# A change to a kernel

A Trainium2 kernel in raw Bass. Each change is traced through the code before it is run; then its result is given, and at the end why.

## The inputs

From the reference program:

~~~python
kernel_name = 'mk_xattn_seq_d4_seqx_r8_c907c8'
~~~

The reference program's inputs, by name, type and shape:

~~~text
x: float32 [1, 1024, 128]
ctx_1024: float32 [1, 6404, 128]
itok_BxS2_4_31999: int32 [1, 6404]
ctxb_2048x64: float32 [1, 6404, 64]
mask_BxS_ff1: float32 [1, 1024]
mask_BxS2_ik0: int32 [1, 6404]
L0_xattn_Wq: float32 [128, 128]
L0_xattn_bq: float32 [128]
L0_xattn_Wk: float32 [128, 128]
L0_xattn_bk: float32 [128]
L0_xattn_Wv: float32 [128, 128]
L0_xattn_bv: float32 [128]
L0_xattn_Wg: float32 [256, 128]
L0_xattn_bg: float32 [128]
L1_xattn_ln1_g: float32 [128]
L1_xattn_ln1_b: float32 [128]
L1_xattn_ln2_g: float32 [128]
L1_xattn_ln2_b: float32 [128]
L1_xattn_ln3_g: float32 [128]
L1_xattn_ln3_b: float32 [128]
L1_xattn_Wq_s: float32 [128, 128]
L1_xattn_Wk_s: float32 [128, 128]
L1_xattn_Wv_s: float32 [128, 128]
L1_xattn_proj_s_w: float32 [128, 128]
L1_xattn_proj_s_b: float32 [128]
L1_xattn_Wq_c: float32 [128, 128]
L1_xattn_Wk_c: float32 [128, 128]
L1_xattn_Wv_c: float32 [128, 128]
L1_xattn_proj_c_w: float32 [128, 128]
L1_xattn_proj_c_b: float32 [128]
L1_xattn_w1: float32 [128, 512]
L1_xattn_b1: float32 [512]
L1_xattn_w2: float32 [512, 128]
L1_xattn_b2: float32 [128]
L2_xattn_Wq: float32 [128, 1024]
L2_xattn_bq: float32 [1024]
L2_xattn_Wk: float32 [128, 1024]
L2_xattn_bk: float32 [1024]
L2_xattn_Wv: float32 [128, 1024]
L2_xattn_bv: float32 [1024]
L2_xattn_Wo: float32 [1024, 128]
L2_xattn_bo: float32 [128]
L2_xattn_gamma: float32 [128]
L2_xattn_beta: float32 [128]
L3_xattn_A: float32 [64, 64]
L3_xattn_Bmat: float32 [128, 64]
L3_xattn_Cmat: float32 [64, 128]
L3_xattn_W_in: float32 [128, 128]
L3_xattn_b_in: float32 [128]
L3_xattn_W_qkv: float32 [384, 128]
L3_xattn_b_qkv: float32 [384]
L3_xattn_W_o: float32 [128, 128]
L3_xattn_b_o: float32 [128]
L3_xattn_W_prog: float32 [128, 64]
L3_xattn_b_prog: float32 [128]
L3_xattn_g1: float32 [128]
L3_xattn_beta1: float32 [128]
L3_xattn_g2: float32 [128]
L3_xattn_beta2: float32 [128]
~~~

## The kernel

This version passes the check below. Parts that the changes do not touch are left out, as marked.

~~~python
from contextlib import ExitStack
import concourse.bass as bass
from concourse import mybir
F32 = mybir.dt.float32
F32R = mybir.dt.float32r
I32 = mybir.dt.int32
ACT = mybir.ActivationFunctionType
ALU = mybir.AluOpType
AX = mybir.AxisListType
P = 128
D = 128
NQ = 1024
QT = NQ // P
HALF = NQ // 2
NK = 6404
KT = -(-NK // P)
KPAD = KT * P
FULL = NK // P
TAIL = NK - FULL * P
CHUNK = 512
# ... lines 21 to 25 left out
class Machine:
    def __init__(self, nc, ctx):
        self.nc, self.ctx, self.counts = nc, ctx, {}
        self.scores = [self.psum(f"scores{i}", [P, NQ]) for i in range(2)]
        self.work = [self.psum(f"work{i}", [P, CHUNK]) for i in range(2)]
# ... lines 31 to 37 left out
    def sb(self, name, shape, dt=F32, ctx=None):
        return (ctx or self.ctx).enter_context(self.nc.sbuf_tensor(name, shape, dt))
    def psum(self, name, shape):
        return self.ctx.enter_context(self.nc.psum_tensor(name, shape, F32))
    def sem(self, name):
        return self.ctx.enter_context(self.nc.semaphore(name))
    def shared(self, name, total):
        if name not in self.counts:
            self.counts[name] = [self.sem(name), 0]
        sem, before = self.counts[name]
        self.counts[name][1] += total
        return sem, before
def constants(m):
    nc = m.nc
    made = m.sem("constants_made")
    with nc.Block() as block:
        @block.gpsimd
        def _(pool):
            nc.gpsimd.memset(m.ident[:, :], 0.0).then_inc(made, 1)
            nc.gpsimd.memset(m.neg_ident[:, :], 0.0).then_inc(made, 1)
            nc.gpsimd.memset(m.ones[:, :], 1.0).then_inc(made, 1)
            pool.wait_ge(made, 3)
            for tile, value in ((m.ident, 1.0), (m.neg_ident, -1.0)):
                nc.gpsimd.affine_select(out=tile[:, :], in_=tile[:, :], compare_op=ALU.not_equal, fill=value,
                                        base=0, pattern=[[-1, P]], channel_multiplier=1).then_inc(made, 1)
            pool.wait_ge(made, 5)
def load_rows(m, tag, dram, rows, n, queue):
    full = n // P
    total = 16 * (len(chunks(full, 13)) + (n > full * P))
    loaded, count = m.shared("rows_loaded", total)
# ... lines 68 to 75 left out
def turn(m, tag, rows, out_t, n, gain=None, shift=None, dram=None):
# ... lines 77 to 81 left out
    with nc.Block() as block:
        @block.sync
        def _(sp):
            if dram is not None:
                loaded, count = load_rows(m, tag, dram, rows, n, sp)
                sp.wait_ge(loaded, count)
            sp.nop().then_inc(landed, 1)
        @block.tensor
        def _(pe):
            pe.wait_ge(landed, l0 + 1)
            for i, (a, w) in enumerate(parts):
                if i >= 2:
                    pe.wait_ge(copied, c0 + i - 1)
                for b, r in chunks(w, P):
                    last = nc.tensor.transpose(m.work[i % 2][:, b:b + r], rows[0:r, (a + b) // P, :],
                                               m.ident[0:r, 0:r])
                last.then_inc(turned, 1)
        @block.vector
        def _(dve):
            for i, (a, w) in enumerate(parts):
                dve.wait_ge(turned, t0 + i + 1)
                if gain is None:
                    nc.vector.tensor_copy(out_t[:, a:a + w], m.work[i % 2][:, 0:w]).then_inc(copied, 1)
                else:
                    nc.vector.tensor_scalar(out_t[:, a:a + w], m.work[i % 2][:, 0:w], gain, shift,
                                            ALU.mult, ALU.add).then_inc(copied, 1)
            dve.wait_ge(copied, c0 + len(parts))
# ... lines 109 to 113 left out
    (got, g0), (rooted, r0) = m.shared("stats", 2 + 2 * tiles), m.shared("stats_rooted", 1)
    (inverted, i0), (scaled, s0) = m.shared("stats_inverted", 1), m.shared("rows_scaled", tiles)
# ... lines 116 to 139 left out
            def _(act):
                act.wait_ge(got, g0 + 2 + 2 * tiles)
                nc.scalar.activation(root[:, :], mean_var[:, :, 1], ACT.Sqrt, bias=eps[:, :]).then_inc(rooted, 1)
                act.wait_ge(rooted, r0 + 1)
def load_columns(m, tag, pairs):
    nc = m.nc
    loaded, before = m.shared("small_loaded", 16 * len(pairs))
    with nc.Block() as block:
        @block.sync
        def _(sp):
            for dst, src in pairs:
                sp.dma_start(dst, src, allow_slow_non_contiguous=True).then_inc(loaded, 16)
            sp.wait_ge(loaded, before + 16 * len(pairs))
def column(v):
    return v.rearrange("(p a) -> p a", a=1)
def row(v):
    return v.rearrange("(a n) -> a n", a=1)
def gated_attention(m, w, scratch_ctx):
    nc = m.nc
    scale = float(D) ** -0.5
    with ExitStack() as ctx:
        sb = lambda name, shape, dt=F32: m.sb(name, shape, dt, ctx)
        wq, wk, wv = (sb(f"g_w{n}", [D, D]) for n in "qkv")
        wg = sb("g_wg", [D, 2, D])
        bq, bk = sb("g_bq", [D, 1]), sb("g_bk", [D, 1])
# ... lines 165 to 181 left out
        k_parts, q_parts = chunks(NK), chunks(NQ)
# ... lines 183 to 185 left out
        cleared, filled, rounded, freed, done = (m.sem(f"g_{s}") for s in
                                                 ("cleared", "filled", "rounded", "freed", "max_done"))
        with nc.Block() as block:
            @block.gpsimd
            def _(pool):
                nc.gpsimd.memset(k_a[:, NK:KPAD].bitcast(F32), 0.0).then_inc(cleared, 1)
                nc.gpsimd.memset(k_b[:, NK:KPAD].bitcast(F32), 0.0).then_inc(cleared, 1)
                nc.gpsimd.memset(first_row[:, :].bitcast(F32), 0.0).then_inc(cleared, 1)
                nc.gpsimd.memset(max_row[:, :].bitcast(F32), 0.0).then_inc(cleared, 1)
                pool.wait_ge(cleared, 4)
                nc.gpsimd.memset(first_row[0:1, :].bitcast(F32), 1.0).then_inc(cleared, 1)
                pool.wait_ge(cleared, 5)
# ... lines 198 to 234 left out
            def _(act):
                for i, (a, n) in enumerate(k_parts + q_parts):
                    act.wait_ge(filled, i + 1)
                    dst, bias = (k_a, bk) if i < nk else (q_a, bq)
                    nc.scalar.activation(dst[:, a:a + n], m.work[i % 2][:, 0:n], ACT.Identity,
                                         bias=bias[:, :]).then_inc(rounded, 1)
            @block.vector
            def _(dve):
                for i, (a, n) in enumerate(k_parts + q_parts):
                    dve.wait_ge(rounded, i + 1)
                    hi, lo, bias = (k_a, k_b, bk) if i < nk else (q_a, q_b, bq)
# ... lines 246 to 248 left out
                    nc.vector.scalar_tensor_tensor(out=lo[:, a:a + n], in0=m.work[i % 2][:, 0:n],
                                                   scalar=bias[:, :], in1=hi[:, a:a + n].bitcast(F32),
                                                   op0=ALU.add, op1=ALU.subtract).then_inc(freed, 1)
                u = nk + nq
                for t0, n in v_parts:
                    dve.wait_ge(filled, u + 1)
                    whole = min(n, FULL - t0)
# ... lines 256 to 262 left out
                    last.then_inc(freed, 1)
                    u += 1
                for j in range(QT):
                    for c, (a, n) in enumerate(k_parts):
                        dve.wait_ge(filled, u + 1)
                        nc.vector.reduce_max(part_max[:, j, c:c + 1], m.work[u % 2][:, 0:n], AX.X).then_inc(freed, 1)
                        u += 1
                    dve.wait_ge(freed, u)
                    nc.vector.reduce_max(query_max[:, j:j + 1], part_max[:, j, :], AX.X).then_inc(done, 1)
                dve.wait_ge(cleared, 5)
                for h, (a, n) in enumerate(q_parts):
                    dve.wait_ge(filled, u + 1)
                    nc.vector.tensor_copy(max_row[0:1, a:a + n], m.work[u % 2][0:1, 0:n]).then_inc(freed, 1)
                    u += 1
                dve.wait_ge(freed, u)
        scored, exped, added, out_copied = (m.sem(f"g_{s}") for s in ("scored", "exped", "added", "out_copied"))
        att_t, den = q_full, sb("g_den", [P, CHUNK])
        att_t = sb("g_att_t", [D, NQ])
        with nc.Block() as block:
            @block.tensor
            def _(pe):
# ... lines 284 to 295 left out
                def add(t):
# ... lines 297 to 305 left out
                    last.then_inc(added, 1)
# ... lines 307 to 312 left out
            def _(act):
                for t in range(KT):
                    act.wait_ge(scored, t + 1)
                    if t >= 3:
                        act.wait_ge(added, t - 2)
                    r = P if t < FULL else TAIL
                    nc.scalar.activation(probs[t % 3][0:r, :], m.scores[t % 2][0:r, :], ACT.Exp,
                                         scale=scale).then_inc(exped, 1)
            @block.vector
            def _(dve):
                dve.wait_ge(added, KT)
                for h in range(2):
                    nc.vector.tensor_copy(att_t[:, h * HALF:(h + 1) * HALF], m.sums[h][:, :]).then_inc(out_copied, 1)
                nc.vector.tensor_copy(den[0:64, :], m.work[0][0:64, :]).then_inc(out_copied, 1)
                dve.wait_ge(out_copied, 3)
        made, taken, link, gate_read, gate_exped = (m.sem(f"g_{s}") for s in
# ... lines 329 to 335 left out
        with nc.Block() as block:
            @block.tensor
            def _(pe):
# ... lines 339 to 341 left out
                for j in range(QT):
# ... lines 343 to 350 left out
                    nc.tensor.matmul(m.sums[j % 2][:, 0:D], q_full[:, q], wg[:, 0, :], start=True,
                                     stop=True).then_inc(made, 1)
            @block.vector
            def _(dve):
# ... lines 355 to 363 left out
                for j in range(QT):
                    dve.wait_ge(made, j + 1)
# ... lines 366 to 372 left out
                    nc.vector.tensor_tensor(gate[:, j, :], m.sums[j % 2][:, 0:D], gate[:, j, :],
                                            ALU.add).then_inc(taken, 1)
# ... lines 375 to 385 left out
            def _(act):
                act.wait_ge(gate_read, 1)
                nc.scalar.activation(gate[:, :, :], gate[:, :, :], ACT.Exp, scale=-1.0).then_inc(gate_exped, 1)
                act.wait_ge(gate_exped, 1)
class Heads:
    def __init__(self, tag, heads, d, keys, scale, causal=False, masked=False):
        self.tag, self.heads, self.d, self.keys, self.scale = tag, heads, d, keys, scale
        self.causal, self.masked = causal, masked
        self.wide = d == 64
        self.blocks = [0, 64] if self.wide else [0, 32, 64]
        self.max_at = 64 if self.wide else 96
        self.tiles = -(-keys // P)
        self.k_parts, self.q_parts = chunks(keys), chunks(NQ)
        self.v_parts = chunks(self.tiles, CHUNK // d if self.wide else 32)
        self.max_parts = [(j, c, a, n) for j in range(QT)
# ... lines 401 to 409 stand in the diff
        prep += [("row", i, a, n) for i, (a, n) in enumerate(self.q_parts)]
        self.prep_units = prep
    def rows(self, t):
        return min(P, self.keys - t * P)
    def first_query(self, t):
        return P * t if self.causal and t >= 2 else 0
    def last_chunk(self, j, c):
        return c == max(cc for jj, cc, _, _ in self.max_parts if jj == j)
def all_values(m, tag, dram, wv, key_t, v_all, keys):
# ... lines 419 to 421 left out
    made, taken, loaded = (m.sem(f"{tag}_v_{n}") for n in ("made", "taken", "loaded"))
    with nc.Block() as block:
        @block.sync
        def _(sp):
            sp.dma_start(wv[:, :], dram).then_inc(loaded, 16)
        @block.tensor
        def _(pe):
            pe.wait_ge(loaded, 16)
            for i, (a, n) in enumerate(parts):
                if i >= 2:
                    pe.wait_ge(taken, i)
                for t in range(a, a + n):
                    r = min(P, keys - t * P)
                    last = nc.tensor.matmul(m.work[i % 2][0:r, (t - a) * width:(t - a + 1) * width],
                                            key_t[:, t * P:t * P + r], wv[:, :], start=True, stop=True)
                last.then_inc(made, 1)
        @block.vector
        def _(dve):
            nc.vector.memset(v_all[:, tiles - 1, :], 0.0).then_inc(taken, 1)
            dve.wait_ge(taken, 1)
            for i, (a, n) in enumerate(parts):
                dve.wait_ge(made, i + 1)
                whole = min(n, keys // P - a)
                if whole:
                    last = nc.vector.tensor_copy(v_all[:, a:a + whole, :],
                                                 m.work[i % 2][:, 0:whole * width].rearrange("p (t w) -> p t w", w=width))
                if whole < n:
                    r = keys - (a + whole) * P
                    last = nc.vector.tensor_copy(v_all[0:r, a + whole, :],
# ... lines 451 to 459 stand in the diff
        k_s = [sb(f"k{i}", [P, keys_w], F32R) for i in range(2)]
        q_s = [sb(f"q{i}", [P, NQ], F32R) for i in range(2)]
        if s.wide:
            k2_s = [sb(f"k2{i}", [P, keys_w], F32R) for i in range(2)]
            q2_s = [sb(f"q2{i}", [P, NQ], F32R) for i in range(2)]
            qm_s = [sb(f"qm{i}", [P, NQ], F32R) for i in range(2)]
            passes = [(k_s, q_s), (k2_s, q2_s)]
            max_q, max_k, row_q = qm_s, k2_s, q2_s
            den_s = sb("den", [P, CHUNK])
            mask_int, mask_bias = sb("mask_int", [P, NT], I32), sb("mask_bias", [P, NT])
        else:
            passes = [(k_s, q_s)]
            max_q, max_k, row_q = q_s, k_s, q_s
# ... lines 473 to 484 stand in the diff
        query_max = sb("query_max", [P, QT])
        inv = sb("inv", [P, QT])
        sem = lambda name: m.sem(f"{tag}_{name}")
        cleared, mask_in, mask_done = sem("cleared"), sem("mask_in"), sem("mask_done")
        mask_zero, keys_in = sem("mask_zero"), sem("keys_in")
        staged, out_staged = ([sem(f"{n}staged{i}") for i in range(2)] for n in ("", "out_"))
        filled, rounded, freed = (sem(n) for n in ("filled", "rounded", "freed"))
        tile_max, max_done, inverted = sem("tile_max"), sem("max_done"), sem("inverted")
        scored, exped, added, acc_taken = (sem(n) for n in ("scored", "exped", "added", "acc_taken"))
        with nc.Block() as block:
            @block.gpsimd
            def _(pool):
                n = 0
                def put(value, ap):
                    nonlocal n
                    nc.gpsimd.memset(ap, value).then_inc(cleared, 1)
                    n += 1
                    pool.wait_ge(cleared, n)
                whole = s.keys // P
# ... lines 504 to 515 stand in the diff
                            put(1.0, wo_s[i][at:at + 1, D:D + 1])
                        put(1.0, k2_s[i][64:65, :].bitcast(F32))
                        put(1.0, qm_s[i][96:97, :].bitcast(F32))
# ... lines 519 to 533 stand in the diff
                    sp.wait_ge(mask_in, 16 * 8)
        if s.masked:
            with nc.Block() as block:
                @block.sync
                def _(sp):
                    whole = s.keys // P
                    sp.dma_start(mask_int[:, 0:whole], masks[0, 0:whole * P].rearrange("(t p) -> p t", p=P),
                                 allow_slow_non_contiguous=True).then_inc(keys_in, 16)
                    sp.dma_start(mask_int[0:s.rows(whole), whole:NT], column(masks[0, whole * P:s.keys]),
                                 allow_slow_non_contiguous=True).then_inc(keys_in, 16)
# ... lines 544 to 549 left out
                def _(dve):
                    for i, (a, n) in enumerate(chunks(s.keys, NQ)):
                        dve.wait_ge(mask_in, 16 * (i + 1))
                        for b in range(2):
                            last = nc.vector.tensor_scalar(k2_s[b][96:97, a:a + n], probs[i % 2][96:97, 0:n].bitcast(I32),
                                                           0.0, MASKED, ALU.is_equal, ALU.mult)
                        last.then_inc(mask_done, 1)
                    dve.wait_ge(keys_in, 32)
                    nc.vector.tensor_scalar(mask_bias[:, :], mask_int[:, :], 0.0, NEVER, ALU.is_equal,
                                            ALU.mult).then_inc(mask_done, 1)
# ... lines 560 to 568 stand in the diff
        U = len(s.out_units) + len(s.prep_units)
        UP = len(s.prep_units)
        first_out = len(s.out_units)
        def unit_base(h):
            return UP if isinstance(h, int) and h == 0 else 2 * UP + (h - 1) * U
        def step_units(h_is_first, has_next):
            units = ([] if h_is_first else s.out_units) + (s.prep_units if has_next is not None else [])
            slots = [[] for _ in range(NT)]
            for u, unit in enumerate(units):
# ... lines 578 to 584 left out
            with engine.Fori(0, (H - 2) // 2) as i:
                step(2 * i + 1, 1, False, i + 2)
                step(2 * i + 2, 0, False, i + 2)
            step(H - 1, 1, False, None)
            finish()
        with nc.Block() as block:
            @block.sync
# ... lines 592 to 605 stand in the diff
                                     w["Wo"][bass.ds(h * d, d), :]).then_inc(out_staged[par], 16)
                stage(0, 0)
# ... lines 608 to 618 stand in the diff
                with sp.Fori(0, (H - 4) // 2) as i:
                    step(2 * i + 1, 1, True)
                    step(2 * i + 2, 0, True)
                step(H - 3, 1, True)
                step(H - 2, 0, False)
                for par in range(2):
                    sp.wait_ge(staged[par], 16 * stage_dmas * (H // 2))
                    sp.wait_ge(out_staged[par], 16 * out_dmas * (H // 2))
            @block.tensor
            def _(pe):
                def fill(unit, base, u, par, h, nth=0):
                    kind, i, a, n = unit
                    bank = work[u % NW]
                    if u >= NW:
                        pe.wait_ge(freed, base + u - NW + 1)
                    if kind == "out":
                        if i == 0:
                            pe.wait_ge(out_staged[par], 16 * out_dmas * nth)
# ... lines 637 to 649 left out
                    elif kind == "k":
                        if i == 0:
                            pe.wait_ge(staged[par], 16 * stage_dmas * nth)
                        last = nc.tensor.matmul(bank[:, 0:n], wk_s[par][:, :], key_t[:, a:a + n], start=True, stop=True)
                    elif kind == "q":
                        last = nc.tensor.matmul(bank[:, 0:n], wq_s[par][:, :], query_t[:, a:a + n], start=True, stop=True)
                    elif kind == "v":
                        for t in range(a, a + n):
                            r = s.rows(t)
                            last = nc.tensor.matmul(bank[0:r, (t - a) * d:(t - a + 1) * d], key_t[:, t * P:t * P + r],
                                                    wv_s[par][:, :], start=True, stop=True)
# ... lines 661 to 667 stand in the diff
                        if edge:
                            last = nc.tensor.matmul(bank[:, n - P:n], m.ident[:, :], masks["later_key"][:, :],
                                                    start=False, stop=True)
                    else:
                        if i == 0:
                            pe.wait_ge(max_done, QT * (h + 1))
                        for c in range(4):
# ... lines 675 to 678 left out
                def score(h, par, t, half):
                    prev = prev_user(t, 2)
                    first = half == (1 if s.first_query(t) >= HALF else 0)
                    if first and not (isinstance(h, int) and h == 0 and prev < 0):
                        pe.wait_ge(exped, h * NT + prev + 1)
# ... lines 684 to 699 left out
                def add(h, par, t, part):
                    if part == 0:
                        pe.wait_ge(exped, h * NT + t + 1)
                        if t == 0 and not (isinstance(h, int) and h == 0):
                            pe.wait_ge(acc_taken, h)
                    if part < 2:
# ... lines 706 to 716 left out
                        else:
                            at = 64 * half + 32 * (t % 2)
                            last = nc.tensor.matmul(m.sums[0][at:at + 32, o], v_s[par][:, t, :], p,
                                                    start=(t < 2), stop=ends)
                    else:
                        for half in range(2):
                            at = 64 * half + 32 * (t % 2)
# ... lines 724 to 726 left out
                    if part == (2 if s.wide else 1):
                        last.then_inc(added, 1)
# ... lines 729 to 731 left out
                def step(h, par, is_first, has_next):
                    base = unit_base(h)
                    slots = step_units(is_first, has_next)
                    pe.wait_ge(freed, base)
# ... lines 736 to 746 left out
                def finish():
                    base = unit_base(H - 1) + first_out
# ... lines 749 to 751 left out
            @block.scalar
            def _(act):
                def split_count(h):
                    return s.n_split * h
                def take(unit, base, u, par, h):
                    kind, i, a, n = unit
                    if kind not in "kq":
# ... lines 759 to 768 stand in the diff
                    for u, unit in enumerate(s.prep_units):
                        take(unit, 0, u, 0, 0)
                def step(h, par, is_first, has_next):
                    base = unit_base(h)
                    slots = step_units(is_first, has_next)
                    for t in range(NT):
                        act.wait_ge(scored, h * NT + t + 1)
                        prev = prev_user(t, s.n_probs)
                        if not (isinstance(h, int) and h == 0 and prev < 0):
                            act.wait_ge(added, h * NT + prev + 1)
                        q0 = s.first_query(t)
                        nc.scalar.activation(probs[t % s.n_probs][:, q0:NQ], m.scores[t % 2][:, q0:NQ], ACT.Exp,
                                             bias=mask_bias[:, t:t + 1] if s.masked else 0.0,
# ... lines 782 to 784 left out
                    act.wait_ge(added, (h + 1) * NT)
                    if not is_first:
                        act.wait_ge(freed, base + first_out)
                    if s.wide:
                        nc.scalar.activation(den_s[:, :], m.sums[1][:, :], ACT.Copy)
                    nc.scalar.activation(acc_s[:, :], m.sums[0][:, :], ACT.Copy).then_inc(acc_taken, 1)
                run(act, prepare, step, lambda: None)
            @block.vector
            def _(dve):
                def take(unit, base, u, par, h):
                    kind, i, a, n = unit
                    bank = work[u % NW]
                    if kind in "kq":
# ... lines 798 to 812 stand in the diff
                        if whole:
                            last = nc.vector.tensor_copy(v_s[par][:, a:a + whole, 0:d],
                                                         bank[:, 0:whole * d].rearrange("p (t d) -> p t d", d=d))
                        if whole < n:
                            r = s.rows(a + whole)
                            last = nc.vector.tensor_copy(v_s[par][0:r, a + whole, 0:d],
                                                         bank[0:r, whole * d:(whole + 1) * d])
# ... lines 820 to 825 stand in the diff
                        last = nc.vector.tensor_copy(row_q[par][s.max_at:s.max_at + 1, a:a + n],
                                                     bank[s.max_at:s.max_at + 1, 0:n])
                    else:
                        dve.wait_ge(filled, base + u + 1)
                        g, j0 = len(a), a[0]
                        out = bank[:, 0:g * (D + 1)].rearrange("p (g n) -> p g n", n=D + 1)
                        nc.vector.reciprocal(inv[:, j0:j0 + g], out[:, :, D]).then_inc(inverted, 1)
# ... lines 833 to 837 left out
                    last.then_inc(freed, 1)
                    if kind == "max" and s.last_chunk(j, c):
                        dve.wait_ge(freed, base + u + 1)
# ... lines 841 to 844 left out
                def step(h, par, is_first, has_next):
                    base = unit_base(h)
# ... lines 847 to 852 left out
                def finish():
                    base = unit_base(H - 1) + first_out
                    for u, unit in enumerate(s.out_units):
                        take(unit, base, u, 1, H - 1)
                    dve.wait_ge(freed, base + first_out)
                run(dve, prepare, step, finish)
def add_row(m, tag, pieces, plain):
    nc = m.nc
    (spread, s0), (made, m0) = m.shared("row_spread", len(pieces) + 1), m.shared("row_made", 1)
    added, a0 = m.shared("row_added", QT)
    with ExitStack() as ctx:
        cols = m.sb(f"{tag}_cols", [P, max(1, len(pieces)), P], ctx=ctx)
        with nc.Block() as block:
            @block.tensor
            def _(pe):
                pe.wait_ge(spread, s0 + len(pieces) + 1)
                for i, (v, w) in enumerate(pieces):
                    nc.tensor.matmul(m.work[0][:, 0:D], cols[0:v.shape[0], i, :], w, start=(i == 0), stop=False)
                nc.tensor.matmul(m.work[0][:, 0:D], m.ones[0:1, :], plain, start=(not pieces),
                                 stop=True).then_inc(made, 1)
            @block.vector
            def _(dve):
# ... lines 875 to 878 left out
                dve.wait_ge(made, m0 + 1)
                for j in range(QT):
                    nc.vector.tensor_tensor(m.x[:, j, :], m.work[0][:, 0:D], m.x[:, j, :],
                                            ALU.add).then_inc(added, 1)
                dve.wait_ge(added, a0 + QT)
def feed_forward(m, w):
    nc = m.nc
    HID = 4
    with ExitStack() as ctx:
        sb = lambda name, shape, dt=F32: m.sb(name, shape, dt, ctx)
# ... lines 889 to 895 left out
        with nc.Block() as block:
# ... lines 897 to 914 left out
            def _(act):
                for n in range(2 * HID):
                    c, h = divmod(n, 2)
                    act.wait_ge(up, n + 1)
                    nc.scalar.activation(hid[:, c, h * HALF:(h + 1) * HALF], m.work[n % 2][:, :], ACT.Gelu,
                                         bias=b1[:, c:c + 1]).then_inc(gelu, 1)
            @block.vector
            def _(dve):
                for j in range(QT):
                    dve.wait_ge(down, j + 1)
                    nc.vector.tensor_tensor(m.x[:, j, :], m.sums[j % 2][:, 0:D], m.x[:, j, :],
                                            ALU.add).then_inc(taken, 1)
                    dve.wait_ge(taken, 2 * j + 1)
                    nc.vector.tensor_tensor(m.x[:, j, :], m.x[:, j, :], b2[:, :], ALU.add).then_inc(taken, 1)
                dve.wait_ge(taken, 2 * QT)
def copy_x(m, tag, dst):
    nc = m.nc
    done = m.sem(f"{tag}_done")
    with nc.Block() as block:
        @block.vector
        def _(dve):
            nc.vector.tensor_copy(dst[:, :, :], m.x[:, :, :]).then_inc(done, 1)
            dve.wait_ge(done, 1)
def normalized_queries(m, tag, gain, shift):
    with ExitStack() as ctx:
        rows = m.sb(f"{tag}_rows", [P, QT, D], ctx=ctx)
        cols = m.sb(f"{tag}_gs", [D, 2], ctx=ctx)
# ... lines 942 to 944 left out
def scan_layer(m, w, out):
# ... lines 946 to 948 left out
    with ExitStack() as ctx:
        sb = lambda name, shape, dt=F32: m.sb(name, shape, dt, ctx)
# ... lines 951 to 960 left out
        made, taken = m.sem("s_made"), m.sem("s_taken")
        with nc.Block() as block:
            @block.tensor
            def _(pe):
                nc.tensor.transpose(m.work[0][:, 0:D], w_in[:, :], m.ident[:, :]).then_inc(made, 1)
                nc.tensor.transpose(m.work[1][0:S, 0:S], a_nat[:, :], m.ident[0:S, 0:S]).then_inc(made, 1)
                pe.wait_ge(taken, 4)
                for h in range(2):
                    nc.tensor.matmul(m.work[h][:, :], w_in_t[:, :], m.x_t[:, h * HALF:(h + 1) * HALF], start=True,
                                     stop=True).then_inc(made, 1)
                for h in range(2):
                    pe.wait_ge(taken, 5 + h)
                    nc.tensor.matmul(m.sums[h][0:S, :], bmat[:, :], y_t[:, h * HALF:(h + 1) * HALF], start=True,
                                     stop=True).then_inc(made, 1)
                for h in range(2):
                    pe.wait_ge(taken, 7 + h)
                    nc.tensor.matmul(m.work[h][0:S, :], a_t[0:S, :], u_t[:, h * HALF:(h + 1) * HALF], start=True,
                                     stop=True).then_inc(made, 1)
# ... lines 979 to 1000 left out
        with nc.Block() as block:
            @block.tensor
            def _(pe):
                with pe.Fori(0, NQ // BLK) as b:
                    pe.wait_ge(u_ready, b + 1)
                    for i in range(BLK):
                        z = m.work[i % 2][0:S, 0:1]
                        if i >= 1:
                            pe.wait_ge(silu_done, b * BLK + i)
                        nc.tensor.matmul(z, a_t[:, :], h_blk[:, i:i + 1], start=True, stop=True).then_inc(summed, 1)
            @block.scalar
            def _(act):
                with act.Fori(0, NQ // BLK) as b:
                    act.wait_ge(u_ready, b + 1)
                    for i in range(BLK):
                        act.wait_ge(summed, b * BLK + i + 1)
                        nc.scalar.activation(h_blk[0:S, i + 1:i + 2], m.work[i % 2][0:S, 0:1], ACT.Silu,
                                             bias=au_blk[:, i:i + 1]).then_inc(silu_done, 1)
            @block.vector
            def _(dve):
                with dve.Fori(0, NQ // BLK) as b:
                    nc.vector.tensor_copy(au_blk[:, :], au_t[:, bass.ds(b * BLK, BLK)]).then_inc(u_ready, 1)
                    dve.wait_ge(silu_done, (b + 1) * BLK)
                    nc.vector.tensor_copy(h_t[:, bass.ds(b * BLK, BLK + 1)], h_blk[0:S, :]).then_inc(h_saved, 1)
                    dve.wait_ge(h_saved, 2 * b + 1)
                    nc.vector.tensor_copy(h_blk[0:S, 0:1], h_blk[0:S, BLK:BLK + 1]).then_inc(h_saved, 1)
                    dve.wait_ge(h_saved, 2 * b + 2)
        summed_s, put, added, stored = (m.sem(f"s_{n}") for n in ("states", "put", "added", "stored"))
        with nc.Block() as block:
            @block.vector
            def _(dve):
                nc.vector.tensor_tensor(h_t[:, 0:NQ], h_t[:, 0:NQ], u_t[:, :], ALU.add).then_inc(summed_s, 1)
                for j in range(QT):
                    dve.wait_ge(put, j + 1)
                    nc.vector.tensor_tensor(m.x[:, j, :], m.work[j % 2][:, 0:D], m.x[:, j, :],
                                            ALU.add).then_inc(added, 1)
            @block.tensor
            def _(pe):
                pe.wait_ge(summed_s, 1)
                for j in range(QT):
                    if j >= 2:
                        pe.wait_ge(added, j - 1)
                    nc.tensor.matmul(m.work[j % 2][:, 0:D], h_t[:, j * P:(j + 1) * P], cmat[:, :], start=True,
                                     stop=True).then_inc(put, 1)
            @block.sync
            def _(sp):
                sp.wait_ge(added, QT)
                sp.dma_start(out.rearrange("(t p) d -> p t d", p=P), m.x[:, :, :]).then_inc(stored, 16)
                sp.wait_ge(stored, 16)
def program(nc, A, out):
    with ExitStack() as ctx:
# ... lines 1052 to 1114 left out
                def _(dve):
                    for j in range(QT):
                        nc.vector.tensor_tensor(m.x[:, j, :], m.x[:, j, :], gb[:, 0, :], ALU.mult).then_inc(scaled, 1)
                    dve.wait_ge(scaled, QT)
                    for j in range(QT):
                        nc.vector.tensor_tensor(m.x[:, j, :], m.x[:, j, :], gb[:, 1, :], ALU.add).then_inc(scaled, 1)
                    dve.wait_ge(scaled, 2 * QT)
        w3 = L[3]
        with ExitStack() as c:
            rows = m.sb("ctx_rows3", [P, KT, D], ctx=c)
            gs = m.sb("gs3", [D, 2], ctx=c)
            loaded = m.sem("ctx3_in")
            with nc.Block() as block:
                @block.sync
                def _(sp):
                    done, count = load_rows(m, "ctx3", ctx_in, rows, NK, sp)
                    sp.dma_start(gs[:, 0:1], column(w3["g1"])).then_inc(loaded, 16)
                    sp.dma_start(gs[:, 1:2], column(w3["beta1"])).then_inc(loaded, 16)
                    sp.wait_ge(done, count)
                    sp.wait_ge(loaded, 32)
# ... lines 1135 to 1148 left out
        head_attention(m, Heads("last", 8, 16, NK, 0.25),
                       dict(Wq=w_t[:, 0:D], Wk=w_t[:, D:2 * D], Wv=w_t[:, 2 * D:3 * D], Wo=w_t[:, 3 * D:4 * D],
                            bq=w3["b_qkv"][0:D], bk=w3["b_qkv"][D:2 * D]), m.ctx_t, m.x_t)
        normalized_queries(m, "ln5", w3["g2"], w3["beta2"])
        with ExitStack() as c:
# ... lines 1154 to 1159 left out
            made, copied = m.sem("prog_made"), m.sem("prog_copied")
            with nc.Block() as block:
                @block.tensor
                def _(pe):
                    for t in range(KT):
                        r = P if t < FULL else TAIL
                        last = nc.tensor.matmul(m.work[0][0:64, 0:1], prog[0:r, t, :], m.ones[0:r, 0:1],
                                                start=(t == 0), stop=(t == KT - 1))
                    last.then_inc(made, 1)
                    nc.tensor.transpose(m.work[1][0:64, 0:D], w_prog[:, :], m.ident[:, :]).then_inc(made, 1)
                @block.vector
                def _(dve):
                    dve.wait_ge(made, 2)
                    nc.vector.tensor_scalar(mean[:, :], m.work[0][0:64, 0:1], 1.0 / NK, None, ALU.mult).then_inc(copied, 1)
                    nc.vector.tensor_copy(w_prog_t[:, :], m.work[1][0:64, 0:D]).then_inc(copied, 1)
                    dve.wait_ge(copied, 2)
# ... lines 1176 to 1195 left out
~~~

## The check

Each version is built for the chip and then run in the instruction-level simulator with its race detector on. The run must end, and the outputs must be finite and agree with the reference within bounds. A version can fail by a data race, a semaphore race, a deadlock, NaN or inf, wrong values, a read of memory that it has not written, or a refusal by the build. The simulator fills memory that was never written with NaN and refuses most reads of bytes that still belong to an earlier tile. The race detector takes semaphore waits and drains, with what follows from them, as order. Queue order serves between TensorE's matmuls and transposes, except in the row-tile case below; on another engine it does not order a compute instruction's write after an earlier compute instruction's read, whatever the distance. It also counts as data races, when nothing orders them, two engines on one PSUM bank and 32-partition quadrant, reads included; two matmuls from different row tiles of one tiling mode into one bank and quadrant; and two Pool instructions in which different Q7 cores both read or both write the same 16 partitions, the cores being counted from each operand's start partition. A wait on an engine's compute instruction covers its earlier compute instructions. Most reads of SBUF or PSUM bytes last written under another tensor's name are refused, padding included.

## Change 1, to the kernel above

~~~diff
--- before.py
+++ after.py
@@ -401,9 +401,10 @@
                           for c, (a, n) in enumerate(chunks((j + 1) * P if causal else keys))]
         self.n_probs = 2 if self.wide else 3
         self.out_units = [("out", c, list(range(a, a + n)), None) for c, (a, n) in enumerate(chunks(QT, 2))]
-        prep = [("k", i, a, n) for i, (a, n) in enumerate(self.k_parts)]
-        prep += [("q", i, a, n) for i, (a, n) in enumerate(self.q_parts)]
+        prep = []
         if self.wide:
+            prep += [("k", i, a, n) for i, (a, n) in enumerate(self.k_parts)]
+            prep += [("q", i, a, n) for i, (a, n) in enumerate(self.q_parts)]
             prep += [("v", i, a, n) for i, (a, n) in enumerate(self.v_parts)]
         self.n_split = len(self.k_parts) + len(self.q_parts)
         prep += [("max", j, c, (a, n)) for j, c, a, n in self.max_parts]
@@ -451,9 +452,77 @@
                                                  m.work[i % 2][0:r, whole * width:(whole + 1) * width])
                 last.then_inc(taken, 1)
             dve.wait_ge(taken, len(parts) + 1)
+def split_projections(m, s, w, key_t, query_t):
+    nc, tag = m.nc, s.tag
+    k_dram = nc.dram_tensor(f"{tag}_k_parts", [2, P, s.keys], F32, kind="Internal").ap()
+    q_dram = nc.dram_tensor(f"{tag}_q_parts", [2, P + 1, NQ], F32, kind="Internal").ap()
+    jobs = [(0, a, n) for a, n in s.k_parts] + [(1, a, n) for a, n in s.q_parts]
+    biased = w["bq"] is not None
+    loads = 4 if biased else 2
+    RING = 4
+    with ExitStack() as ctx:
+        hi = [m.sb(f"{tag}_hi{i}", [P, CHUNK], F32R, ctx) for i in range(RING)]
+        lo = [m.sb(f"{tag}_lo{i}", [P, CHUNK], F32R, ctx) for i in range(RING)]
+        weights = [m.sb(f"{tag}_w{n}_all", [D, P], ctx=ctx) for n in "kq"]
+        bias = [m.sb(f"{tag}_b{n}_all", [P, 1], ctx=ctx) for n in "kq"]
+        zeros = m.sb(f"{tag}_zeros", [1, NQ], ctx=ctx)
+        loaded, i0 = m.shared("split_loaded", 16 * loads)
+        cleared, z0 = m.shared("split_cleared", 3)
+        made, m0 = m.shared("split_made", len(jobs))
+        rounded, r0 = m.shared("split_rounded", len(jobs))
+        parted, p0 = m.shared("split_parted", len(jobs))
+        stored, s0 = m.shared("split_stored", 32 * len(jobs) + 16)
+        with nc.Block() as block:
+            @block.sync
+            def _(sp):
+                sp.wait_ge(cleared, z0 + 3)
+                sp.dma_start(weights[0][:, :], w["Wk"]).then_inc(loaded, 16)
+                sp.dma_start(weights[1][:, :], w["Wq"]).then_inc(loaded, 16)
+                if biased:
+                    sp.dma_start(bias[0][:, :], column(w["bk"])).then_inc(loaded, 16)
+                    sp.dma_start(bias[1][:, :], column(w["bq"])).then_inc(loaded, 16)
+                sp.dma_start(q_dram[0, P:P + 1, :], zeros[:, :]).then_inc(stored, 16)
+                for u, (which, a, n) in enumerate(jobs):
+                    dst = (k_dram, q_dram)[which]
+                    sp.wait_ge(parted, p0 + u + 1)
+                    sp.dma_start(dst[0, 0:P, a:a + n], hi[u % RING][:, 0:n].bitcast(F32)).then_inc(stored, 16)
+                    sp.dma_start(dst[1, 0:P, a:a + n], lo[u % RING][:, 0:n].bitcast(F32)).then_inc(stored, 16)
+                sp.wait_ge(stored, s0 + 32 * len(jobs) + 16)
+            @block.gpsimd
+            def _(pool):
+                nc.gpsimd.memset(bias[0][:, :], 0.0).then_inc(cleared, 1)
+                nc.gpsimd.memset(bias[1][:, :], 0.0).then_inc(cleared, 1)
+                nc.gpsimd.memset(zeros[:, :], 0.0).then_inc(cleared, 1)
+            @block.tensor
+            def _(pe):
+                pe.wait_ge(loaded, i0 + 16 * loads)
+                for u, (which, a, n) in enumerate(jobs):
+                    if u >= 2:
+                        pe.wait_ge(parted, p0 + u - 1)
+                    nc.tensor.matmul(m.work[u % 2][:, 0:n], weights[which][:, :],
+                                     (key_t, query_t)[which][:, a:a + n], start=True, stop=True).then_inc(made, 1)
+            @block.scalar
+            def _(act):
+                act.wait_ge(loaded, i0 + 16 * loads)
+                for u, (which, a, n) in enumerate(jobs):
+                    act.wait_ge(made, m0 + u + 1)
+                    if u >= RING:
+                        act.wait_ge(stored, s0 + 32 * (u - RING + 1) + 16)
+                    nc.scalar.activation(hi[u % RING][:, 0:n], m.work[u % 2][:, 0:n], ACT.Identity,
+                                         bias=bias[which][:, :]).then_inc(rounded, 1)
+            @block.vector
+            def _(dve):
+                for u, (which, a, n) in enumerate(jobs):
+                    dve.wait_ge(rounded, r0 + u + 1)
+                    nc.vector.scalar_tensor_tensor(out=lo[u % RING][:, 0:n], in0=m.work[u % 2][:, 0:n],
+                                                   scalar=bias[which][:, :], in1=hi[u % RING][:, 0:n].bitcast(F32),
+                                                   op0=ALU.add, op1=ALU.subtract).then_inc(parted, 1)
+    return k_dram, q_dram
 def head_attention(m, s, w, key_t, query_t, masks=None):
     nc, tag, d = m.nc, s.tag, s.d
     H, NT = s.heads, s.tiles
+    if not s.wide:
+        k_dram, q_dram = split_projections(m, s, w, key_t, query_t)
     with ExitStack() as ctx:
         sb = lambda name, shape, dt=F32: m.sb(f"{tag}_{name}", shape, dt, ctx)
         keys_w = NT * P
@@ -473,12 +542,12 @@
         v_w = 64 if s.wide else 32
         v_s = [sb(f"v{i}", [P, NT, v_w]) for i in range(2)]
         probs = [sb(f"probs{i}", [P, NQ]) for i in range(s.n_probs)]
-        wk_s, wq_s = ([sb(f"{n}{i}", [D, P]) for i in range(2)] for n in ("wk", "wq"))
         if s.wide:
+            wk_s, wq_s = ([sb(f"{n}{i}", [D, P]) for i in range(2)] for n in ("wk", "wq"))
+            bk_s, bq_s = ([sb(f"{n}{i}", [P, 1]) for i in range(2)] for n in ("bk", "bq"))
             wv_s = [sb(f"wv{i}", [D, d]) for i in range(2)]
         else:
             v_all, wv = sb("v_all", [P, NT, H * d]), sb("wv", [D, H * d])
-        bk_s, bq_s = ([sb(f"{n}{i}", [P, 1]) for i in range(2)] for n in ("bk", "bq"))
         wo_s = [sb(f"wo{i}", [P, D + 1]) for i in range(2)]
         acc_s = sb("acc", [P, CHUNK])
         part_max = sb("part_max", [P, QT, 13])
@@ -504,12 +573,12 @@
                 if s.masked:
                     nc.gpsimd.memset(mask_int[:, :], 0).then_inc(mask_zero, 1)
                 for i in range(2):
-                    for t in (wk_s[i], wq_s[i], bk_s[i], bq_s[i], wo_s[i]):
+                    for t in (wo_s[i],) + ((wk_s[i], wq_s[i], bk_s[i], bq_s[i]) if s.wide else ()):
                         put(0.0, t[:, :])
                 for i in range(2):
-                    if whole < NT:
-                        put(0.0, k_s[i][:, s.keys:keys_w].bitcast(F32))
                     if s.wide:
+                        if whole < NT:
+                            put(0.0, k_s[i][:, s.keys:keys_w].bitcast(F32))
                         for t in (k2_s[i], q2_s[i], qm_s[i]):
                             put(0.0, t[:, :].bitcast(F32))
                         for at in (0, 32, 64, 96):
@@ -519,15 +588,23 @@
                         if whole < NT:
                             put(0.0, v_s[i][:, whole, :])
                     else:
-                        put(1.0, bk_s[i][96:97, :])
+                        put(0.0, q_s[i][:, :].bitcast(F32))
                         put(0.0, v_s[i][:, :, :])
                         put(1.0, v_s[i][:, 0:whole, d:d + 1])
                         if whole < NT:
                             put(1.0, v_s[i][0:s.rows(whole), whole, d:d + 1])
             if not s.wide:
+                @block.vector
+                def _(dve):
+                    for i in range(2):
+                        nc.vector.memset(k_s[i][:, :].bitcast(F32), 0.0).then_inc(keys_in, 1)
+                    for i in range(2):
+                        dve.wait_ge(keys_in, i + 1)
+                        nc.vector.memset(k_s[i][96:97, 0:s.keys].bitcast(F32), 1.0).then_inc(keys_in, 1)
+                    dve.wait_ge(keys_in, 4)
                 @block.sync
                 def _(sp):
-                    sp.wait_ge(cleared, 10)
+                    sp.wait_ge(cleared, 2)
                     for i in range(2):
                         for at in (0, 32, 64, 96):
                             sp.dma_start(wo_s[i][at + d:at + d + 1, D:D + 1], m.ones[0:1, 0:1]).then_inc(mask_in, 16)
@@ -560,9 +637,10 @@
                     dve.wait_ge(mask_done, i + 2)
         if not s.wide:
             all_values(m, tag, w["Wv"], wv, key_t, v_all, s.keys)
-        stage_dmas = 2 * len(s.blocks) + (1 if s.wide else 0)
+        stacked = list(zip(s.blocks, (0, 0, 1), (0, 1, 0)))
+        stage_dmas = 2 * len(s.blocks) + 1
         out_dmas = 2 if s.wide else 4
-        if w["bq"] is not None:
+        if s.wide:
             stage_dmas += 2 * len(s.blocks)
         work = m.work if s.wide else m.work + [m.sums[1]]
         NW = len(work)
@@ -592,14 +670,21 @@
             def _(sp):
                 def stage(h, par):
                     cols = bass.ds(h * d, d)
+                    if not s.wide:
+                        for at, k_part, q_part in stacked:
+                            sp.dma_start(k_s[par][at:at + d, 0:s.keys].bitcast(F32),
+                                         k_dram[k_part, cols, :]).then_inc(staged[par], 16)
+                            sp.dma_start(q_s[par][at:at + d, :].bitcast(F32),
+                                         q_dram[q_part, cols, :]).then_inc(staged[par], 16)
+                        sp.dma_start(q_s[par][s.max_at:s.max_at + 1, :].bitcast(F32),
+                                     q_dram[0, P:P + 1, :]).then_inc(staged[par], 16)
+                        return
                     for at in s.blocks:
                         sp.dma_start(wk_s[par][:, at:at + d], w["Wk"][:, cols]).then_inc(staged[par], 16)
                         sp.dma_start(wq_s[par][:, at:at + d], w["Wq"][:, cols]).then_inc(staged[par], 16)
-                        if w["bq"] is not None:
-                            sp.dma_start(bk_s[par][at:at + d, :], column(w["bk"])[cols, :]).then_inc(staged[par], 16)
-                            sp.dma_start(bq_s[par][at:at + d, :], column(w["bq"])[cols, :]).then_inc(staged[par], 16)
-                    if s.wide:
-                        sp.dma_start(wv_s[par][:, :], w["Wv"][:, cols]).then_inc(staged[par], 16)
+                        sp.dma_start(bk_s[par][at:at + d, :], column(w["bk"])[cols, :]).then_inc(staged[par], 16)
+                        sp.dma_start(bq_s[par][at:at + d, :], column(w["bq"])[cols, :]).then_inc(staged[par], 16)
+                    sp.dma_start(wv_s[par][:, :], w["Wv"][:, cols]).then_inc(staged[par], 16)
                 def stage_out(h, par):
                     for at in ((0, 64) if s.wide else (0, 32, 64, 96)):
                         sp.dma_start(wo_s[par][at:at + d, 0:D],
@@ -608,11 +693,15 @@
                 stage(1, 1)
                 stage_out(0, 0)
                 stage_out(1, 1)
-                sp.wait_ge(freed, UP)
-                stage(2, 0)
+                if s.wide:
+                    sp.wait_ge(freed, UP)
+                    stage(2, 0)
                 def step(h, par, more):
-                    sp.wait_ge(freed, unit_base(h))
-                    if more:
+                    if not s.wide:
+                        sp.wait_ge(added, h * NT)
+                        stage(h + 1, 1 - par)
+                    elif more:
+                        sp.wait_ge(freed, unit_base(h))
                         stage(h + 2, par)
                     sp.wait_ge(freed, unit_base(h) + first_out)
                     stage_out(h + 1, 1 - par)
@@ -661,7 +750,10 @@
                     elif kind == "max":
                         j, c, (a, n) = i, a, n
                         if j == 0 and c == 0:
-                            pe.wait_ge(freed, base + u)
+                            if s.wide:
+                                pe.wait_ge(freed, base + u)
+                            else:
+                                pe.wait_ge(staged[par], 16 * stage_dmas * nth)
                         edge = s.causal and s.last_chunk(j, c)
                         last = nc.tensor.matmul(bank[:, 0:n], max_q[par][:, j * P:(j + 1) * P],
                                                 max_k[par][:, a:a + n], start=True, stop=not edge)
@@ -759,10 +851,9 @@
                         return
                     act.wait_ge(filled, base + u + 1)
                     dst, bias = (k_s, bk_s) if kind == "k" else (q_s, bq_s)
-                    if s.wide:
-                        again = k2_s if kind == "k" else qm_s
-                        nc.scalar.activation(again[par][0:64, a:a + n], work[u % NW][0:64, 0:n], ACT.Identity,
-                                             bias=bias[par][0:64, :])
+                    again = k2_s if kind == "k" else qm_s
+                    nc.scalar.activation(again[par][0:64, a:a + n], work[u % NW][0:64, 0:n], ACT.Identity,
+                                         bias=bias[par][0:64, :])
                     nc.scalar.activation(dst[par][:, a:a + n], work[u % NW][:, 0:n], ACT.Identity,
                                          bias=bias[par][:, :]).then_inc(rounded, 1)
                 def prepare():
@@ -798,15 +889,10 @@
                         dve.wait_ge(rounded, s.n_split * h + i + 1 + (len(s.k_parts) if kind == "q" else 0))
                         bias = bk_s if kind == "k" else bq_s
                         hi = (k_s if kind == "k" else q_s)[par]
-                        if s.wide and kind == "q":
-                            lo, r = q2_s[par], slice(0, 64)
-                        else:
-                            lo, r = hi, slice(64, 128 if s.wide else 96) if kind == "k" else slice(32, 64)
+                        lo, r = (hi, slice(64, 128)) if kind == "k" else (q2_s[par], slice(0, 64))
                         last = nc.vector.scalar_tensor_tensor(out=lo[r, a:a + n], in0=bank[r, 0:n], scalar=bias[par][r, :],
                                                               in1=hi[r, a:a + n].bitcast(F32), op0=ALU.add,
                                                               op1=ALU.subtract)
-                        if not s.wide and kind == "q" and i == len(s.q_parts) - 1:
-                            last = nc.vector.tensor_copy(v_s[par][:, :, 0:d], v_all[:, :, bass.ds(h * d, d)])
                     elif kind == "v":
                         dve.wait_ge(filled, base + u + 1)
                         whole = min(n, s.keys // P - a)
@@ -820,6 +906,8 @@
                     elif kind == "max":
                         j, c, (a, n) = i, a, n
                         dve.wait_ge(filled, base + u + 1)
+                        if not s.wide and j == 0 and c == 0:
+                            nc.vector.tensor_copy(v_s[par][:, :, 0:d], v_all[:, :, bass.ds(h * d, d)])
                         last = nc.vector.reduce_max(part_max[:, j, c:c + 1], bank[:, 0:n], AX.X)
                     elif kind == "row":
                         dve.wait_ge(filled, base + u + 1)
~~~

### Trace

1. Hunks in order.
- `Heads`: non-wide `prep` loses "k" and "q" units; "max" and "row" stay.
- `split_projections`: rings `hi`/`lo` of 4, `weights`, `bias`, `zeros`, DRAM `k_dram`/`q_dram`, banks `m.work[0/1]`, semaphores `split_*`.
- `head_attention`: calls it when not wide.
- Allocation: `wk_s`, `wq_s`, `bk_s`, `bq_s` become wide only.
- Clearing: `q_s` by Pool, `k_s` by VectorE with `keys_in`, `wait_ge(cleared, 2)`.
- `stage_dmas` is 7 when not wide; `stage` loads from DRAM; `step` waits on `added`.
- `fill` "max" waits on `staged`; ScalarE and VectorE "k"/"q" paths become wide only; the `v_s` copy moves to the first max unit.

2. Arithmetic of the blocks. `stacked` is (0,0,0), (32,0,1), (64,1,0): k-hi·q-hi, k-hi·q-lo, k-lo·q-hi. Row 96 holds 1.0 in `k_s` for columns 0:keys and the maximum row in `q_s`. Rows 16 to 31 and the like are zeroed in both tiles. The DMA puts `q_dram[0, P]` (zeros) into row 96 before each maximum. The products are those of the old code.

3. Initial clearing. The first two `put` calls are `wo_s[0]`, `wo_s[1]`, so `sp.wait_ge(cleared, 2)` covers what the ones DMAs overwrite; every `put` waits for itself. VectorE makes `keys_in` 1, 2 with full memsets, and waits i+1 before each row memset. For i=1 value 2 could seem reachable by memset 0 plus row memset 0, but both follow memset 1 on the same strict FIFO, so its earlier instruction is covered. Start partition 96 is a quadrant start. Pad columns 6404 to 6527 are zero under this tile's name, so the last tile's full-row exp reads defined bytes.

4. Split block, inputs. `sp.wait_ge(cleared, z0 + 3)` precedes the loads, so the bias memset and bias DMA are ordered. TensorE and ScalarE wait for `i0 + 16 * loads`, the full total: 64 biased, 32 otherwise. Without a bias, `bias` keeps zeros, and the chain cleared → loaded → made → rounded brings it to ScalarE and VectorE. The three Pool memsets touch different tiles, all from partition 0.

5. Split block, PSUM. Job u uses `work[u % 2]`. TensorE at u=2 waits `parted` 1, so VectorE has read job 0, and ScalarE read it before `rounded`. ScalarE and VectorE on one bank are ordered by `rounded`. The read of `hi` by VectorE for job 0 is finished before ScalarE's job 4, since `made` 5 needs `parted` 3. PSUM closes there.

6. Split block, ring and DMA. Jobs: 13 key chunks plus 2 query chunks, 15 in all for NK=6404. Is `hi[0]` free at job 4? ScalarE does `act.wait_ge(stored, s0 + 32 * (u - RING + 1) + 16)`, which is s0+48 at u=4. The intended contributors are the `zeros` store (16) and job 0's two stores (32). SyncE issues after `parted` only: `sp.wait_ge(parted, p0 + u + 1)`, with no wait on `stored` inside the loop. When ScalarE reaches u=4, TensorE has seen `parted` 3, so jobs 0, 1 and 2 are parted and SyncE may have issued 1+6 = 7 DMAs, all incrementing `split_stored`, 112 in possible total.

7. Can 48 be met otherwise? Completion is not FIFO per issuing engine, and the Trainium skill's page "DMA: Bandwidth & Descriptors" warns that two DMAs in flight on one semaphore let the later one's engine completions fill the earlier count, stating one semaphore per in-flight slot. Here `zeros` (16) plus both stores of job 1 (32) give 48 with job 0's stores still reading `hi[0]` and `lo[0]`. ScalarE would then overwrite `hi[0]`, and VectorE `lo[0]` after `rounded`. The `zeros` source is one row, while the others span 128 partitions, so even their engine counts differ.

8. Does another edge close it? TensorE waits `parted`, VectorE waits `rounded`, and neither depends on a store. SyncE's final `sp.wait_ge(stored, s0 + 32 * len(jobs) + 16)` is the full total, but comes after all jobs. Job 14 waits s0+32·11+16 = s0+368, with stores up to job 12 possibly issued (432). The same condition holds at every u from 4 to 14. It also holds for any non-wide call with fewer keys but more than four jobs. Nothing printed closes it.

9. DRAM reads by `stage` follow the full `stored` wait and the end of the block, so they are ordered. Widths fit: `k_dram[k_part, cols, :]` is [d, keys].

10. Restaging with H=8. `stage(0,0)`, `stage(1,1)`, then steps 1 to 6 stage heads 2 to 7, four stages per parity; the final wait 16·7·4 matches. In step h, `sp.wait_ge(added, h * NT)` means heads 0 to h−1 are added, so scores of head h−1, the last user of `k_s[1-par]`, are done. Row writes into `q_s[1-par]` precede those scores. The wait in TensorE is `16 * stage_dmas * nth`, a full count per parity, because the next stage of that parity is issued two heads later. The argument passed as `nth` stands in left-out lines.

11. Moved copy. VectorE copies `v_s[par]` for head h after `filled` of the first max unit; that matmul follows head h−2's adds in TensorE order. The following `reduce_max` increments `freed`, covering the copy. The removed `pe.wait_ge(freed, base + u)` guarded VectorE's lo writes, now replaced by the DMA wait. Bank reuse keeps `base + u - NW + 1`.

12. Hang? `added` h·NT is reached at the end of step h−1, while SyncE is at most waiting for step h−1's out units. No cycle appears. Space: the split tiles (16 KiB of rings, 4 KiB of zeros and small ones) close before the main tiles open, and the main set shrinks.

13. Weighing. The restaging and the clearing hold. The fault is the partial wait on `split_stored`: several unordered DMAs can meet it. It stands in the program on every schedule and comes first, in the first non-wide attention. A data race on `hi`/`lo` follows from the same wait; the ambiguous wait itself is the nearer report. The doubt left is whether the detector orders the completions of one queue's DMAs. The forecast is a semaphore race.

Verdict before the run: it fails with a semaphore race (chance of passing: 30 in 100).

### Result

The version failed with a semaphore race.

~~~text
SemaphoreRace: Activation (I-3833) waits for semaphore $134 split_stored >= 192, which can be met by SP (I-3737) (incremented it to 160), SP (I-3739) (incremented it to 176), SP (I-3740) (incremented it to 192) and also by SP (I-3745) (incremented it to 240), SP (I-3746) (incremented it to 256), SP (I-3748) (incremented it to 272): on hardware the wait may pass after either.
~~~

## Trying a fix

Steps 6 to 8 found this fault. Base 144 makes 192 ScalarE's `u = 4` wait. The `zeros` store and job 0's pair supply 160, 176 and 192, while job 2's pair and job 3's first store (240, 256, 272) also count on `split_stored`. Each ring slot needs its own count.

~~~diff
--- before.py
+++ after.py
@@ -472,5 +472,9 @@
         rounded, r0 = m.shared("split_rounded", len(jobs))
         parted, p0 = m.shared("split_parted", len(jobs))
-        stored, s0 = m.shared("split_stored", 32 * len(jobs) + 16)
+        slots = []
+        for i in range(RING):
+            lead = 16 if i == 0 else 0
+            slot_sem, before = m.shared(f"split_stored{i}", lead + 32 * len(jobs[i::RING]))
+            slots.append((slot_sem, before + lead))
         with nc.Block() as block:
             @block.sync
@@ -482,11 +486,13 @@
                     sp.dma_start(bias[0][:, :], column(w["bk"])).then_inc(loaded, 16)
                     sp.dma_start(bias[1][:, :], column(w["bq"])).then_inc(loaded, 16)
-                sp.dma_start(q_dram[0, P:P + 1, :], zeros[:, :]).then_inc(stored, 16)
+                sp.dma_start(q_dram[0, P:P + 1, :], zeros[:, :]).then_inc(slots[0][0], 16)
                 for u, (which, a, n) in enumerate(jobs):
                     dst = (k_dram, q_dram)[which]
                     sp.wait_ge(parted, p0 + u + 1)
+                    stored = slots[u % RING][0]
                     sp.dma_start(dst[0, 0:P, a:a + n], hi[u % RING][:, 0:n].bitcast(F32)).then_inc(stored, 16)
                     sp.dma_start(dst[1, 0:P, a:a + n], lo[u % RING][:, 0:n].bitcast(F32)).then_inc(stored, 16)
-                sp.wait_ge(stored, s0 + 32 * len(jobs) + 16)
+                for i, (stored, s0) in enumerate(slots):
+                    sp.wait_ge(stored, s0 + 32 * len(jobs[i::RING]))
             @block.gpsimd
             def _(pool):
@@ -508,5 +514,6 @@
                     act.wait_ge(made, m0 + u + 1)
                     if u >= RING:
-                        act.wait_ge(stored, s0 + 32 * (u - RING + 1) + 16)
+                        stored, s0 = slots[u % RING]
+                        act.wait_ge(stored, s0 + 32 * (u // RING))
                     nc.scalar.activation(hi[u % RING][:, 0:n], m.work[u % 2][:, 0:n], ACT.Identity,
                                          bias=bias[which][:, :]).then_inc(rounded, 1)
~~~

At job u the slot's wait counts every store issued on its semaphore so far, the `zeros` store included for slot 0. The slot's next stores follow `parted` u + 1, hence ScalarE's wait. The final waits cover all four totals before the DRAM tensors are read. Three more semaphores are taken from a limited supply, a small risk. A larger one is a second fault in the restaging, where the argument `nth` rests on left-out lines. Chance of passing: 80 in 100.

The patched version passed the check.

The pass confirms that a count per ring slot clears the reported race; the patched version was not run on a chip. The patch cures the fault: each reuse wait takes the full count issued on its slot, and the ring keeps its depth of four. It gives up three more semaphores and no part of the change. The feared second fault in the restaging did not show. The three hunks were tested only together, and the check names no other fault.

## Why change 1 failed

The deciding rule is in the Trainium skill's page "DMA: Bandwidth & Descriptors", and the message shows the case: completion is not FIFO per issuing engine, so a partial count on a semaphore that in-flight slots share can be met by another slot's stores, when these are ordered neither after the wait nor after the increments that the wait counts. Before the change there was no ring stored by DMA to reuse: the parts were written straight into `k_s` and `q_s`. By that page a chip could be harmed too: ScalarE may overwrite `hi[0]` while job 0's store still reads it, a corruption not run.

The trace in hindsight. Steps 6 and 7 decided it, and the result confirms the shared-semaphore cause.

False in step 3: "both follow memset 1". Memset 0 stands before memset 1 in VectorE's queue; only the row memset of `k_s[0]` follows it. The conclusion holds, since that row memset cannot raise `keys_in` unless memset 1 is covered.

False in step 6: "1+6 = 7 DMAs" and "112 in possible total". Job 3 may be parted as well, giving 9 DMAs and 144.

False in step 7: that both stores of job 1 can be complete while job 0's stores still read `hi[0]`. All these stores span 128 partitions and use the same 16 rings, and within one ring a later packet's write comes after an earlier packet's read. The danger is one engine that lags on job 0 while the others fill the count with their increments for later stores.

False in step 8: "stores up to job 12 possibly issued (432)". Job 13 may be issued too, giving 464.

False in step 13: "in the first non-wide attention". The base of 144 is 32·4 + 16, likely an earlier call of four jobs, which never reaches `u >= RING`.

The result settles the doubt about completions on one queue. The `hi`/`lo` race named beside it hangs on the same wait, and the patched version passed without it. Step 10 left `nth` open, on left-out lines; the pass shows no fault there.

To carry over. When a ring of buffers is stored by DMA, check that each reuse wait cannot be met by stores of other slots or by a one-off DMA on the same semaphore. A partial count is unsafe when it can be met by an increment that is ordered neither after the wait nor after the increments that the wait counts.
